# A change to a kernel

A Trainium2 kernel in Tile for eight cores. Each change is traced through the code before it is run; then its result is given, and at the end why.

## The reference

~~~python
import numpy as np
import jax
import jax.numpy as jnp
def _softmax(x, axis=-1):
    return jax.nn.softmax(x, axis=axis)
def _gelu(x):
    return jax.nn.gelu(x, approximate=True)
def _silu(x):
    return jax.nn.silu(x)
def _sigmoid(x):
    return jax.nn.sigmoid(x)
def _layernorm(x, axis=-1, eps=1e-5):
    m = jnp.mean(x, axis=axis, keepdims=True)
    v = jnp.var(x, axis=axis, keepdims=True)
    return (x - m) / jnp.sqrt(v + eps)
def _scatter_add(tgt, idx, src, axis=0):
    return tgt.at[idx].add(src)
def _segment_sum(src, seg, n):
    return jax.ops.segment_sum(src, seg, n)
kernel_name = 'mk_metaformer_d1_conv_nchw256_f18715'
def setup_float32(seed: int = 0):
    np.random.seed(seed)
    _w = jnp.asarray
    def _rec_inputs():
        import jax
        import jax.numpy as jnp
        _gk = jax.random.key(0)
        x = -0.000929 + 1 * jax.random.normal(jax.random.fold_in(_gk, 1), (1, 256, 64, 64), jnp.float32)
        return x
    x = _rec_inputs()
    def _L0_conv_setup():
        import jax, jax.numpy as jnp
        import numpy as np
        N_FEAT = 256
        NUM_HEADS = 8
        EPS = 1e-12
        def _l2norm(t):
            n = jnp.linalg.norm(t, axis=-1, keepdims=True)
            return t / jnp.maximum(n, EPS)
        key = jax.random.key(0)
        k1, k2, k3 = jax.random.split(key, 3)
        b, c, h, w = (1, N_FEAT, 64, 64)
        x = jax.random.normal(k1, (b, c, h, w), dtype=jnp.float32)
        w_qkv = jax.random.normal(k2, (3 * c, c), dtype=jnp.float32) * (1.0 / np.sqrt(c))
        w_proj = jax.random.normal(k3, (c, c), dtype=jnp.float32) * (1.0 / np.sqrt(c))
        temperature = jnp.ones((NUM_HEADS, 1, 1), dtype=jnp.float32)
        return {'x': x, 'w_qkv': w_qkv, 'w_proj': w_proj, 'temperature': temperature}
    _L0_conv_all = _L0_conv_setup()
    _L0_conv_in = {k: v for k, v in _L0_conv_all.items() if k in ('w_qkv', 'w_proj', 'temperature', )}
    del _L0_conv_all
    def _L0_ffn_setup():
        import jax, jax.numpy as jnp
        import numpy as np
        N_EXPERTS = 8
        TOP_K = 2
        key = jax.random.key(0)
        ks = jax.random.split(key, 5)
        B, T, C, E, H = (8, 2048, 256, 8, 682)
        scale = 1.0 / np.sqrt(C)
        return {'x': jax.random.normal(ks[0], (B, T, C), dtype=jnp.float32), 'router_w': jax.random.normal(ks[1], (E, C), dtype=jnp.float32) * scale, 'w1': jax.random.normal(ks[2], (E, H, C), dtype=jnp.float32) * scale, 'w2': jax.random.normal(ks[3], (E, C, H), dtype=jnp.float32) * (1.0 / np.sqrt(H)), 'w3': jax.random.normal(ks[4], (E, H, C), dtype=jnp.float32) * scale}
    _L0_ffn_all = _L0_ffn_setup()
    _L0_ffn_in = {k: v for k, v in _L0_ffn_all.items() if k in ('router_w', 'w1', 'w2', 'w3', )}
    del _L0_ffn_all
    return {
        "x": x,
        "L0_conv_w_qkv": _L0_conv_in["w_qkv"],
        "L0_conv_w_proj": _L0_conv_in["w_proj"],
        "L0_conv_temperature": _L0_conv_in["temperature"],
        "L0_ffn_router_w": _L0_ffn_in["router_w"],
        "L0_ffn_w1": _L0_ffn_in["w1"],
        "L0_ffn_w2": _L0_ffn_in["w2"],
        "L0_ffn_w3": _L0_ffn_in["w3"],
    }
def reference_float32(x, L0_conv_w_qkv, L0_conv_w_proj, L0_conv_temperature, L0_ffn_router_w, L0_ffn_w1, L0_ffn_w2, L0_ffn_w3):
    import jax
    import jax.numpy as jnp
    def _L0_conv_ref(x, w_qkv, w_proj, temperature):
        import jax, jax.numpy as jnp
        import numpy as np
        N_FEAT = 256
        NUM_HEADS = 8
        EPS = 1e-12
        def _l2norm(t):
            n = jnp.linalg.norm(t, axis=-1, keepdims=True)
            return t / jnp.maximum(n, EPS)
        b, c, h, w = x.shape
        heads = temperature.shape[0]
        d = c // heads
        hw = h * w
        xf = x.reshape(b, c, hw)
        qkv = jnp.einsum('oc,bcs->bos', w_qkv, xf)
        qkv = qkv.reshape(b, 3, heads, d, hw)
        q, k, v = (qkv[:, 0], qkv[:, 1], qkv[:, 2])
        q = jnp.swapaxes(q, -2, -1)
        k = jnp.swapaxes(k, -2, -1)
        v = jnp.swapaxes(v, -2, -1)
        q = _l2norm(q)
        k = _l2norm(k)
        attn = jnp.einsum('bhsd,bhtd->bhst', q, k) * temperature[None]
        attn = jax.nn.softmax(attn, axis=-1)
        out = jnp.einsum('bhst,bhtd->bhsd', attn, v)
        out = out.transpose(0, 2, 1, 3).reshape(b, c, h, w)
        out = jnp.einsum('oc,bchw->bohw', w_proj, out)
        return out
    def _L0_ffn_ref(x, router_w, w1, w2, w3):
        import jax, jax.numpy as jnp
        import numpy as np
        N_EXPERTS = 8
        TOP_K = 2
        B, T, C = x.shape
        flat = x.reshape(-1, C)
        logits = flat @ router_w.T
        probs = jax.nn.softmax(logits, axis=-1)
        topk_probs, topk_idx = jax.lax.top_k(probs, TOP_K)
        topk_probs = topk_probs / (jnp.sum(topk_probs, axis=-1, keepdims=True) + 1e-09)
        onehot = jax.nn.one_hot(topk_idx, N_EXPERTS, dtype=flat.dtype)
        gates = jnp.einsum('nk,nke->ne', topk_probs, onehot)
        h1 = jnp.einsum('nc,ehc->neh', flat, w1)
        h3 = jnp.einsum('nc,ehc->neh', flat, w3)
        h = jax.nn.silu(h1) * h3
        y = jnp.einsum('neh,ech->nec', h, w2)
        out = jnp.einsum('ne,nec->nc', gates, y)
        return out.reshape(B, T, C)
    def _gn(v, G=32, eps=1e-5):
        B_, C_, H_, W_ = v.shape
        g = v.reshape(B_, G, C_ // G, H_, W_)
        m = jnp.mean(g, axis=(2, 3, 4), keepdims=True)
        s = jnp.var(g, axis=(2, 3, 4), keepdims=True)
        return ((g - m) / jnp.sqrt(s + eps)).reshape(v.shape)
    def _ln_c(v, eps=1e-6):
        m = jnp.mean(v, axis=1, keepdims=True)
        s = jnp.var(v, axis=1, keepdims=True)
        return (v - m) / jnp.sqrt(s + eps)
    def _ln_t(v, eps=1e-5):
        m = jnp.mean(v, axis=-1, keepdims=True)
        s = jnp.var(v, axis=-1, keepdims=True)
        return (v - m) / jnp.sqrt(s + eps)
    def _to_tokens(v):
        B_, C_, H_, W_ = v.shape
        return v.reshape(B_, C_, H_ * W_).transpose(0, 2, 1)
    def _from_tokens(t, like):
        B_, C_, H_, W_ = like.shape
        return t.transpose(0, 2, 1).reshape(B_, C_, H_, W_)
    x = x + _L0_conv_ref(_ln_c(x), L0_conv_w_qkv, L0_conv_w_proj, L0_conv_temperature)
    t = _to_tokens(x)
    t = t + _L0_ffn_ref(_ln_t(t), L0_ffn_router_w, L0_ffn_w1, L0_ffn_w2, L0_ffn_w3)
    x = _from_tokens(t, x)
    return x
_drawn_inputs = setup_float32
def setup_float32(seed=0):
    import zlib
    import numpy as np
    out = dict(_drawn_inputs(seed))
    spreads = {'L0_conv_temperature': (1.0, 0.2)}
    factors = {}
    for name, (base, spread) in spreads.items():
        noise = np.random.default_rng([zlib.crc32(name.encode()), seed]).standard_normal(out[name].shape)
        drawn = base * np.exp(spread * noise) if base else spread * noise
        out[name] = jnp.asarray(drawn.astype(out[name].dtype))
    for name, factor in factors.items():
        out[name] = (out[name] * factor).astype(out[name].dtype)
    return out
def setup_inputs():
    return {k: jnp.asarray(v).astype(jnp.bfloat16) for k, v in setup_float32(0).items()}
def reference(**inputs):
    out = reference_float32(**{k: v.astype(jnp.float32) for k, v in inputs.items()})
    return jax.tree.map(lambda v: v.astype(jnp.bfloat16), out)
~~~

## The kernel

This version passes the check below. Lines that stand in the diff are not repeated here, as marked.

~~~python
# ... lines 1 to 3 stand in the diff
from concourse.masks import make_identity
F32 = mybir.dt.float32
BF = mybir.dt.bfloat16
# ... lines 7 to 12 stand in the diff
NT = S // P
D = 32
E = 8
H = 682
HP = 768
# ... lines 18 to 26 stand in the diff
    nc = tc.nc
    x = ins["x"]
    w_qkv = ins["L0_conv_w_qkv"]
    w_proj = ins["L0_conv_w_proj"]
    temp = ins["L0_conv_temperature"]
    router = ins["L0_ffn_router_w"]
    w1, w2, w3 = ins["L0_ffn_w1"], ins["L0_ffn_w2"], ins["L0_ffn_w3"]
    out = outs[0]
    pid = nc.partition_id()
    x2 = x.rearrange("b c h w -> (b c) (h w)")
    xv = x2.rearrange("(k p) s -> p k s", p=P)
    xo = x2.rearrange("(k p) (j r) -> p k j r", p=P, r=256)
    ov = out.rearrange("b c h w -> (b c) (h w)").rearrange("(k p) (j r) -> p k j r", p=P, r=256)
    with (
        tc.sbuf_pool(name="const", bufs=1) as const,
# ... lines 42 to 192 stand in the diff
                    tp = ps_m.tile([P, 2, P], BF, name="m")
                    for o in range(2):
                        nc.tensor.transpose(tp[:, o, :], wp_nat[:, o, k * P:(k + 1) * P], ident[:])
                    nc.vector.tensor_copy(wpT[:, k, :], tp[:].rearrange("p o c -> p (o c)"))
                rn32 = small.tile([E, C], F32, name="rn32")
                nc.vector.tensor_copy(rn32[:], r_nat[:])
                tpr = ps_m.tile([P, 2, E], F32, name="m")
                for k in range(2):
                    nc.tensor.transpose(tpr[:, k, :], rn32[:, k * P:(k + 1) * P], ident32[0:E, 0:E])
                nc.vector.tensor_copy(rT[:], tpr[:])
                for wi, wn in enumerate((w1n, w3n)):
                    for k in range(2):
                        tp = ps_m.tile([P, HP], BF, name="m")
                        for t in range(HT):
                            nc.tensor.transpose(tp[:, t * P:(t + 1) * P], wn[:, t, k * P:(k + 1) * P], ident[:])
                        o = (wi * 2 + k) * HP
                        nc.vector.tensor_copy(wmine[:, o:o + HP], tp[:])
                for t0 in range(0, HT, 3):
                    tp = ps_m.tile([P, 3, C], BF, name="m")
                    for t in range(3):
                        for k in range(2):
                            nc.tensor.transpose(tp[:, t, k * P:(k + 1) * P], w2n[:, k, (t0 + t) * P:(t0 + t + 1) * P], ident[:])
                    o = 4 * HP + t0 * C
                    nc.vector.tensor_copy(wmine[:, o:o + 3 * C], tp[:].rearrange("p t c -> p (t c)"))
                with tc.collective(replica_groups=GROUPS, shared_outs=[wex[:]], sems=1) as cc:
# ... lines 218 to 313 stand in the diff
~~~

## The check

Each version is built for the chip and then run in the instruction-level simulator with its race detector on. The run must end, and the outputs must be finite and agree with the reference within bounds. A version can fail by a data race, a semaphore race, a deadlock, NaN or inf, wrong values, a read of memory that it has not written, or a refusal by the build. The simulator fills memory that was never written with NaN and refuses most reads of bytes that still belong to an earlier tile. Tile gives a tile its slot at its first write; tiles of one tag take their slots in the order in which the code first writes them, while other ready work may be reordered; a deadlock over slots is found when the kernel is built. The race detector takes semaphore waits and drains, with what follows from them, as order. Queue order serves between TensorE's matmuls and transposes, except in the row-tile case below; on another engine it does not order a compute instruction's write after an earlier compute instruction's read, whatever the distance. It also counts as data races, when nothing orders them, two engines on one PSUM bank and 32-partition quadrant, reads included; two matmuls from different row tiles of one tiling mode into one bank and quadrant; and two Pool instructions in which different Q7 cores both read or both write the same 16 partitions, the cores being counted from each operand's start partition. A wait on an engine's compute instruction covers its earlier compute instructions. Most reads of SBUF or PSUM bytes last written under another tensor's name are refused, padding included.

## Change 1, to the kernel above

~~~diff
--- before.py
+++ after.py
@@ -1,3 +1,4 @@
+import numpy as np
 import concourse.bass as bass
 import concourse.tile as tile
 from concourse import mybir
@@ -7,6 +8,7 @@
 ALU = mybir.AluOpType
 ACT = mybir.ActivationFunctionType
 AX = mybir.AxisListType
+ONE2 = float(np.frombuffer(np.uint32(0x3F803F80).tobytes(), np.float32)[0])
 P = 128
 C = 256
 S = 4096
@@ -18,9 +20,8 @@
 HT = HP // P
 WF = 4 * HP + HT * C
 GROUPS = [list(range(8))]
-NCH = 4
-JJ = 16 // NCH
-SC = JJ * 256
+CHUNKS = (4, 4, 4, 3, 1)
+GT = 8
 def input_shard_spec():
     return {}
 def kernel(tc, ins, outs):
@@ -42,151 +43,179 @@
         tc.sbuf_pool(name="big", bufs=1) as big,
         tc.sbuf_pool(name="work", bufs=2) as work,
         tc.sbuf_pool(name="small", bufs=2) as small,
+        tc.sbuf_pool(name="pt", bufs=4) as ptp,
+        tc.psum_pool(name="ps_s", bufs=2) as ps_s,
+        tc.psum_pool(name="ps_av", bufs=1) as ps_av,
+        tc.psum_pool(name="ps_h", bufs=2) as ps_h,
+        tc.psum_pool(name="ps_m", bufs=1) as ps_m,
     ):
-        x_sb = big.tile([P, 2, S], BF, name="x_sb")
-        wq_nat = const.tile([96, C], BF, name="wq_nat")
-        for i in range(3):
-            nc.scalar.dma_start(out=wq_nat[i * 32:(i + 1) * 32, :], in_=w_qkv[bass.ds(pid * 32 + i * 256, 32), :])
-        for g in range(4):
-            nc.sync.dma_start(out=x_sb[:, :, g * 1024:(g + 1) * 1024], in_=xv[:, :, g * 1024:(g + 1) * 1024])
-        t_sb = const.tile([P, 1], BF, name="t_sb")
-        nc.gpsimd.dma_start(out=t_sb[:], in_=temp.rearrange("h a b -> h (a b)")[bass.ds(pid, 1), :].broadcast_to([P, 1]))
-        wp_nat = const.tile([P, 2, C], BF, name="wp_nat")
-        nc.scalar.dma_start(out=wp_nat[:], in_=w_proj.rearrange("(k p) c -> p k c", p=P))
-        r_nat = const.tile([E, C], BF, name="r_nat")
-        nc.scalar.dma_start(out=r_nat[:], in_=router[:, :])
+        qx = big.tile([P, S], BF, name="qx")
+        kx = big.tile([P, S], BF, name="kx")
+        vx = big.tile([P, NT, 33], BF, name="vx")
+        wmine = big.tile([P, WF], BF, name="wmine")
         w1n = big.tile([P, HT, C], BF, name="w1n")
         w3n = big.tile([P, HT, C], BF, name="w3n")
         w2n = big.tile([P, 2, HP], BF, name="w2n")
-        HM = 5 * P
-        for wn, w in ((w1n, w1), (w3n, w3)):
-            nc.gpsimd.memset(wn[:, 5, :], 0.0)
-            wsel = w[bass.ds(pid, 1), :, :]
-            nc.sync.dma_start(out=wn[:, 0:5, :], in_=wsel[:, 0:HM, :].rearrange("e (t p) c -> p (e t) c", p=P))
-            nc.sync.dma_start(out=wn[0:H - HM, 5, :], in_=wsel[:, HM:H, :].rearrange("e h c -> (e h) c"))
-        nc.gpsimd.memset(w2n[:, :, H:HP], 0.0)
-        nc.sync.dma_start(out=w2n[:, :, 0:H], in_=w2[bass.ds(pid, 1), :, :].rearrange("e (k p) h -> p (e k) h", p=P))
         xown = big.tile([P, 2, 16, D], BF, name="xown")
-        for k in range(2):
-            nc.scalar.dma_start(out=xown[:, k, :, :], in_=xo[:, k, :, bass.ds(pid * D, D)])
+        ht = big.tile([P, 2, HP], BF, name="ht")
+        wq_nat = const.tile([96, C], BF, name="wq_nat")
+        t_sb = const.tile([P, 1], BF, name="t_sb")
+        tf = const.tile([P, 1], F32, name="tf")
+        wp_nat = const.tile([P, 2, C], BF, name="wp_nat")
+        r_nat = const.tile([E, C], BF, name="r_nat")
         ident = const.tile([P, P], BF, name="ident")
-        make_identity(nc, ident[:])
         ident32 = const.tile([P, P], F32, name="ident32")
-        make_identity(nc, ident32[:])
-        mhalf = const.tile([P, 1], F32, name="mhalf")
-        nc.gpsimd.memset(mhalf[:], -0.5)
-        wall = big.tile([P, 2, 97], BF, name="wall")
+        mhalf = const.tile([P, 3 * GT], F32, name="mhalf")
+        wall = const.tile([P, 2, 97], BF, name="wall")
         onesc = const.tile([P, 1], BF, name="onesc")
-        nc.vector.memset(onesc[:], 1.0)
-        nc.vector.memset(wall[:, :, 96:97], 1.0)
-        qx = big.tile([P, S], BF, name="qx")
-        kx = big.tile([P, S], BF, name="kx")
-        vx = big.tile([P, NT, 33], BF, name="vx")
-        nc.gpsimd.memset(qx[32:64, :], 0.0)
-        nc.gpsimd.memset(qx[64:128, :], 0.0)
-        nc.gpsimd.memset(kx[32:64, :], 0.0)
-        nc.gpsimd.memset(kx[64:128, :], 0.0)
-        nc.gpsimd.memset(kx[32:33, :], 1.0)
-        nc.gpsimd.memset(vx[:, :, 32:33], 1.0)
-        xsq = big.tile([P, 2, S], BF, name="xsq")
+        warm = const.tile([P, 512], BF, name="warm")
+        dum = const.tile([P, 1], F32, name="dum")
         wpT = const.tile([P, 2, C], BF, name="wpT")
         rT = const.tile([P, 2, E], F32, name="rT")
-        wmine = big.tile([P, WF], BF, name="wmine")
-        wex = big.tile([P, E, WF], BF, name="wex")
-        recv = big.tile([P, NCH, E, 2 * JJ * D], BF, name="recv")
-        tf = const.tile([P, 1], F32, name="tf")
-        nc.vector.tensor_copy(tf[:], t_sb[:])
-        with tc.psum_pool(name="pp", bufs=2) as pp:
+        sel4 = const.tile([P, 2, E], F32, name="sel4")
+        fold = const.tile([P, D], F32, name="fold")
+        with tc.sbuf_pool(name="xp", bufs=1) as xp:
+            x_sb = xp.tile([P, 2, S], BF, name="x_sb")
+            xsq = xp.tile([P, 2, S], BF, name="xsq")
+            for i in range(3):
+                nc.scalar.dma_start(out=wq_nat[i * 32:(i + 1) * 32, :], in_=w_qkv[bass.ds(pid * 32 + i * 256, 32), :])
+            cuts = (0, 1024, 2048, 3072, 3584, 4096)
+            for lo, hi in zip(cuts[:-1], cuts[1:]):
+                nc.sync.dma_start(out=x_sb[:, :, lo:hi], in_=xv[:, :, lo:hi])
+            make_identity(nc, ident[:])
+            nc.gpsimd.dma_start(out=t_sb[:], in_=temp.rearrange("h a b -> h (a b)")[bass.ds(pid, 1), :].broadcast_to([P, 1]))
+            nc.sync.dma_start(out=wp_nat[:], in_=w_proj.rearrange("(k p) c -> p k c", p=P))
+            nc.sync.dma_start(out=r_nat[:], in_=router[:, :])
+            HM = 5 * P
+            for wn, w in ((w1n, w1), (w3n, w3)):
+                nc.gpsimd.memset(wn[:, 5, :], 0.0)
+                wsel = w[bass.ds(pid, 1), :, :]
+                nc.sync.dma_start(out=wn[:, 0:5, :], in_=wsel[:, 0:HM, :].rearrange("e (t p) c -> p (e t) c", p=P))
+                nc.sync.dma_start(out=wn[0:H - HM, 5, :], in_=wsel[:, HM:H, :].rearrange("e h c -> (e h) c"))
+            nc.sync.dma_start(out=w2n[:, :, 0:H], in_=w2[bass.ds(pid, 1), :, :].rearrange("e (k p) h -> p (e k) h", p=P))
+            for k in range(2):
+                nc.sync.dma_start(out=xown[:, k, :, :], in_=xo[:, k, :, bass.ds(pid * D, D)])
+            nc.vector.memset(warm[:], 0.0)
+            nc.vector.memset(dum[:], 1.0)
+            nc.vector.memset(onesc[:], 1.0)
+            nc.vector.memset(wall[:, :, 96:97], 1.0)
+            nc.vector.memset(vx[:, :, 32:33], 1.0)
+            nc.scalar.activation(dum[:], dum[:], ACT.Sqrt)
+            nc.gpsimd.memset(mhalf[:], -0.5)
+            for r in (slice(32, 64), slice(64, 128)):
+                nc.gpsimd.memset(qx[r, :].bitcast(F32), 0.0)
+                nc.vector.memset(kx[r, :].bitcast(F32), 0.0)
+            nc.gpsimd.memset(kx[32:33, :].bitcast(F32), ONE2)
+            wps = ps_m.tile([P, 512], F32, name="m")
+            for i in range(16):
+                nc.tensor.matmul(wps[:], lhsT=warm[:, 0:P], rhs=warm[:], start=True, stop=True)
             wsum = small.tile([96, 1], F32, name="wsum")
             nc.vector.reduce_sum(wsum[:], wq_nat[:], axis=AX.X)
             wmean = small.tile([96, 1], F32, name="wmean")
             nc.vector.tensor_scalar(out=wmean[:], in0=wsum[:], scalar1=1.0 / C, scalar2=None, op0=ALU.mult)
             wcen = small.tile([96, C], BF, name="wcen")
             nc.vector.tensor_scalar(out=wcen[:], in0=wq_nat[:], scalar1=wmean[:], scalar2=None, op0=ALU.subtract)
+            wtp = ps_av.tile([P, 2, 96], BF, name="wtp", tag="av")
             for k in range(2):
-                tp = pp.tile([P, 512], BF, name="tp", tag="tq")
-                nc.tensor.transpose(tp[:, 0:96], wcen[:, k * P:(k + 1) * P], ident[0:96, 0:96])
-                nc.vector.tensor_copy(wall[:, k, 0:96], tp[:, 0:96])
-            NG = 4
-            TG = NT // NG
-            for g in range(NG):
-                sl = slice(g * 1024, (g + 1) * 1024)
-                nc.vector.tensor_tensor(out=xsq[:, 0, sl], in0=x_sb[:, 0, sl], in1=x_sb[:, 0, sl], op=ALU.mult)
-                nc.scalar.activation(xsq[:, 1, sl], x_sb[:, 1, sl], ACT.Square)
-                ps = pp.tile([P, 2, 4, 128], F32, name="qkv")
-                for i in range(TG):
-                    t = g * TG + i
-                    o = ps[:, i // 4, i % 4, :]
-                    ts = slice(t * P, (t + 1) * P)
-                    for k in range(2):
-                        nc.tensor.matmul(o[:, 0:97], lhsT=x_sb[:, k, ts], rhs=wall[:, k, :], start=(k == 0 and i % 4 == 0), stop=(k == 1), skip_group_check=True)
-                    for k in range(2):
-                        nc.tensor.matmul(o[:, 97:98], lhsT=xsq[:, k, ts], rhs=onesc[:], start=False, stop=(k == 1), skip_group_check=True)
-                pv = ps.rearrange("p a b f -> p (a b) f")
-                st = small.tile([P, 3, TG], F32, name="st")
-                sqt = work.tile([P, TG, 64], F32, name="sqt")
-                nc.scalar.activation(sqt[:], pv[:, :, 0:64], ACT.Square)
-                nc.vector.reduce_sum(st[:, 1:3, :].rearrange("p a t -> p t a"), sqt[:].rearrange("p t (a d) -> p t a d", a=2), axis=AX.X)
-                sm = small.tile([P, TG, 2], F32, name="sm")
-                nc.vector.tensor_scalar(out=sm[:], in0=pv[:, :, 96:98], scalar1=1.0 / C, scalar2=None, op0=ALU.mult)
-                m2 = small.tile([P, TG], F32, name="m2")
+                nc.tensor.transpose(wtp[:, k, :], wcen[:, k * P:(k + 1) * P], ident[0:96, 0:96])
+            nc.vector.tensor_copy(wall[:, :, 0:96], wtp[:])
+            nc.vector.tensor_copy(tf[:], t_sb[:])
+            for lo, hi in zip(cuts[:-1], cuts[1:]):
+                nc.vector.tensor_tensor(out=xsq[:, 0, lo:hi], in0=x_sb[:, 0, lo:hi], in1=x_sb[:, 0, lo:hi], op=ALU.mult)
+                nc.scalar.activation(xsq[:, 1, lo:hi], x_sb[:, 1, lo:hi], ACT.Square)
+            xr = x_sb[:].rearrange("p k (h c j) -> p k j h c", j=16, h=2)
+            xqr = xsq[:].rearrange("p k (h c j) -> p k j h c", j=16, h=2)
+            def qkv_group(g):
+                tl = slice(g * GT, (g + 1) * GT)
+                gp = [ps_h.tile([P, 4, P], F32, name="h") for _ in range(2)]
+                sqt = work.tile([P, GT, 2, 32], F32, name="sqt")
+                n2 = small.tile([P, GT, 2], F32, name="n2")
+                sm = small.tile([P, GT, 2], F32, name="sm")
+                for b in range(2):
+                    bl = slice(b * 4, b * 4 + 4)
+                    for i in range(4):
+                        t = g * GT + b * 4 + i
+                        for k in range(2):
+                            nc.tensor.matmul(gp[b][:, i, 0:97], lhsT=xr[:, k, t // 2, t % 2, :], rhs=wall[:, k, :], start=(k == 0 and i == 0), stop=(k == 1), skip_group_check=True)
+                        for k in range(2):
+                            nc.tensor.matmul(gp[b][:, i, 97:98], lhsT=xqr[:, k, t // 2, t % 2, :], rhs=onesc[:], start=False, stop=(k == 1), skip_group_check=True)
+                    nc.scalar.activation(sqt[:, bl, :, :], gp[b][:, :, 0:64].rearrange("p i (a d) -> p i a d", a=2), ACT.Square)
+                    nc.vector.tensor_scalar(out=sm[:, bl, :], in0=gp[b][:, :, 96:98], scalar1=1.0 / C, scalar2=None, op0=ALU.mult)
+                    nc.vector.reduce_sum(n2[:, bl, :], sqt[:, bl, :, :], axis=AX.X)
+                m2 = small.tile([P, GT], F32, name="m2")
                 nc.vector.tensor_tensor(out=m2[:], in0=sm[:, :, 0], in1=sm[:, :, 0], op=ALU.mult)
-                var = small.tile([P, TG], F32, name="var")
+                var = small.tile([P, GT], F32, name="var")
                 nc.vector.tensor_tensor(out=var[:], in0=sm[:, :, 1], in1=m2[:], op=ALU.subtract)
-                nc.vector.tensor_scalar(out=var[:], in0=var[:], scalar1=0.0, scalar2=1e-6, op0=ALU.max, op1=ALU.add)
-                nc.vector.reciprocal(st[:, 0, :], var[:])
-                sr = small.tile([P, 3, TG], F32, name="sr")
-                nc.scalar.activation(sr[:], st[:], ACT.Sqrt)
-                nf = small.tile([P, 2, TG], F32, name="nf")
+                nf = small.tile([P, GT, 3], F32, name="nf")
+                nc.vector.tensor_scalar(out=nf[:, :, 2], in0=var[:], scalar1=0.0, scalar2=1e-6, op0=ALU.max, op1=ALU.add)
+                nc.vector.scalar_tensor_tensor(out=nf[:, :, 0:2], in0=nf[:, :, 2:3].broadcast_to([P, GT, 2]), scalar=1e-24, in1=n2[:], op0=ALU.mult, op1=ALU.max)
+                f = small.tile([P, GT, 3], F32, name="f")
+                if g == 0:
+                    rf = small.tile([P, GT, 3], F32, name="rf")
+                    nc.vector.reciprocal(rf[:], nf[:])
+                    nc.scalar.activation(f[:], rf[:], ACT.Sqrt)
+                    nc.scalar.activation(dum[:], f[:, 0, 0:1], ACT.Exp, scale=0.0)
+                else:
+                    nc.gpsimd.tensor_tensor(out=f[:].rearrange("p i a -> p (i a)"), in0=nf[:].rearrange("p i a -> p (i a)"), in1=mhalf[:], op=ALU.pow)
+                qk = work.tile([P, 2, GT, 32], BF, name="qk")
                 for a in range(2):
-                    nc.vector.tensor_tensor(out=nf[:, a, :], in0=sr[:, 1 + a, :], in1=sr[:, 0, :], op=ALU.mult)
-                nc.vector.tensor_scalar(out=nf[:], in0=nf[:], scalar1=1e-12, scalar2=None, op0=ALU.max)
-                rf = small.tile([P, 2, TG], F32, name="rf")
-                nc.vector.reciprocal(rf[:], nf[:])
-                fq = small.tile([P, 2, TG], F32, name="fq")
-                nc.vector.scalar_tensor_tensor(out=fq[:, 0, :], in0=rf[:, 0, :], scalar=tf[:], in1=sr[:, 0, :], op0=ALU.mult, op1=ALU.mult)
-                nc.vector.tensor_tensor(out=fq[:, 1, :], in0=rf[:, 1, :], in1=sr[:, 0, :], op=ALU.mult)
-                qk = work.tile([P, TG, 64], BF, name="qk")
-                for a in range(2):
-                    nc.vector.tensor_tensor(out=qk[:, :, a * 32:(a + 1) * 32], in0=pv[:, :, a * 32:(a + 1) * 32],
-                                            in1=fq[:, a, :].unsqueeze(2).broadcast_to([P, TG, 32]), op=ALU.mult)
-                nc.vector.tensor_tensor(out=vx[:, g * TG:(g + 1) * TG, 0:32], in0=pv[:, :, 64:96],
-                                        in1=sr[:, 0, :].unsqueeze(2).broadcast_to([P, TG, 32]), op=ALU.mult)
-                tq = pp.tile([32, 1024], BF, name="tq", tag="tq")
-                tk = pp.tile([32, 1024], BF, name="tk")
-                for i in range(TG):
-                    nc.tensor.transpose(tq[:, i * P:(i + 1) * P], qk[:, i, 0:32], ident[:])
-                    nc.tensor.transpose(tk[:, i * P:(i + 1) * P], qk[:, i, 32:64], ident[:])
-                nc.vector.tensor_copy(
-                    qx[0:32, :].rearrange("d (j c) -> d c j", j=16)[:, g * 64:(g + 1) * 64, :],
-                    tq[:].rearrange("d (c j) -> d c j", j=16))
-                nc.scalar.copy(kx[0:32, sl], tk[:])
-        with (
-            tc.psum_pool(name="ps_s", bufs=2) as ps_s,
-            tc.psum_pool(name="ps_av", bufs=1) as ps_av,
-            tc.psum_pool(name="ps_h", bufs=1) as ps_h,
-            tc.psum_pool(name="ps_m", bufs=1) as ps_m,
-            tc.sbuf_pool(name="pt", bufs=4) as ptp,
-        ):
-            def attention(cb):
-                av = ps_av.tile([P, 2 * JJ, 33], F32, name="av")
-                for t in range(NT):
-                    sp = ps_s.tile([P, SC], F32, name="sp")
-                    for hh in range(SC // 512):
-                        o = cb * SC + hh * 512
-                        nc.tensor.matmul(sp[:, hh * 512:(hh + 1) * 512], lhsT=kx[:, t * P:(t + 1) * P], rhs=qx[:, o:o + 512], start=True, stop=True)
-                    pt = ptp.tile([P, SC], BF, name="pt")
+                    for b in range(2):
+                        bl = slice(b * 4, b * 4 + 4)
+                        nc.vector.tensor_tensor(out=qk[:, a, bl, :], in0=gp[b][:, :, a * 32:a * 32 + 32], in1=f[:, bl, a:a + 1].broadcast_to([P, 4, 32]), op=ALU.mult)
+                tq = ps_m.tile([P, GT * P], BF, name="m")
+                for i in range(GT):
+                    nc.tensor.transpose(tq[0:32, i * P:(i + 1) * P], qk[:, 0, i, :], ident[:])
+                cl = slice(g * GT * P, (g + 1) * GT * P)
+                if g == 0:
+                    nc.scalar.activation(qx[0:32, cl], tq[0:32, :], ACT.Copy, scale=tf[0:32])
+                    tk = ps_av.tile([P, GT * P], BF, name="tk", tag="av")
+                else:
+                    nc.vector.tensor_scalar(out=qx[0:32, cl], in0=tq[0:32, :], scalar1=tf[0:32], scalar2=None, op0=ALU.mult)
+                    tk = ps_m.tile([P, GT * P], BF, name="m")
+                for i in range(GT):
+                    nc.tensor.transpose(tk[0:32, i * P:(i + 1) * P], qk[:, 1, i, :], ident[:])
+                nc.vector.tensor_copy(kx[0:32, cl], tk[0:32, :])
+                for b in range(2):
+                    bl = slice(b * 4, b * 4 + 4)
+                    nc.vector.tensor_tensor(out=vx[:, g * GT + b * 4:g * GT + b * 4 + 4, 0:32], in0=gp[b][:, :, 64:96], in1=f[:, bl, 2:3].broadcast_to([P, 4, 32]), op=ALU.mult)
+            for g in range(NT // GT):
+                qkv_group(g)
+        make_identity(nc, ident32[:])
+        nc.gpsimd.memset(w2n[:, :, H:HP], 0.0)
+        nc.gpsimd.memset(sel4[:], 0.0)
+        for q in range(2):
+            for i in range(4):
+                nc.gpsimd.memset(sel4[i * 32:(i + 1) * 32, q, 4 * q + i:4 * q + i + 1], 0.5)
+        nc.gpsimd.tensor_tensor(out=fold[:], in0=ident32[:, 0:32], in1=ident32[:, 32:64], op=ALU.add)
+        nc.gpsimd.tensor_tensor(out=fold[:], in0=fold[:], in1=ident32[:, 64:96], op=ALU.add)
+        nc.gpsimd.tensor_tensor(out=fold[:], in0=fold[:], in1=ident32[:, 96:128], op=ALU.add)
+        nc.gpsimd.memset(ht[:, :, H:HP], 0.0)
+        with tc.sbuf_pool(name="big2", bufs=1) as big2:
+            wex = big2.tile([P, E, WF], BF, name="wex")
+            def attention(j0, nr):
+                sc = nr * 256
+                tb = max(1, 1024 // sc)
+                av = ps_av.tile([P, 2 * nr, 33], F32, name="av")
+                for t in range(0, NT, tb):
+                    sp = ps_s.tile([P, tb, sc], F32, name="sp")
+                    for b in range(tb):
+                        for h0 in range(0, sc, 512):
+                            w = min(512, sc - h0)
+                            o = j0 * 256 + h0
+                            nc.tensor.matmul(sp[:, b, h0:h0 + w], lhsT=kx[:, (t + b) * P:(t + b + 1) * P], rhs=qx[:, o:o + w], start=True, stop=True)
+                    pt = ptp.tile([P, tb, sc], BF, name="pt")
                     nc.scalar.activation(pt[:], sp[:], ACT.Exp)
-                    for s in range(2 * JJ):
-                        nc.tensor.matmul(av[:, s, :], lhsT=pt[:, s * P:(s + 1) * P], rhs=vx[:, t, :],
-                                         start=(t == 0 and s == 0), stop=(t == NT - 1), skip_group_check=True)
-                rc = small.tile([P, 2 * JJ], F32, name="rc")
+                    for b in range(tb):
+                        for s in range(2 * nr):
+                            nc.tensor.matmul(av[:, s, :], lhsT=pt[:, b, s * P:(s + 1) * P], rhs=vx[:, t + b, :],
+                                             start=(t + b == 0 and s == 0), stop=(t + b == NT - 1), skip_group_check=True)
+                rc = small.tile([P, 2 * nr], F32, name="rc")
                 nc.vector.reciprocal(rc[:], av[:, :, 32])
-                a_sb = work.tile([P, 2, JJ, D], BF, name="a_sb")
+                a_sb = work.tile([P, 2, nr, D], BF, name="a_sb")
                 for half in range(2):
                     nc.vector.tensor_tensor(
                         out=a_sb[:, half, :, :], in0=av[:].rearrange("p (j h) d -> p j h d", h=2)[:, :, half, 0:32],
-                        in1=rc[:].rearrange("p (j h) -> p j h", h=2)[:, :, half].unsqueeze(2).broadcast_to([P, JJ, 32]), op=ALU.mult)
+                        in1=rc[:].rearrange("p (j h) -> p j h", h=2)[:, :, half].unsqueeze(2).broadcast_to([P, nr, 32]), op=ALU.mult)
                 return a_sb
             def weights_prep():
                 for k in range(2):
@@ -218,96 +247,163 @@
                     (sem,) = cc.sems
                     inc = cc.remote_dma_broadcast_einops(wex[:], wmine[:], remote_sem=sem, repeat="R p f -> S p R f")
                     cc.wait_inc(sem, inc, acquire=[wex[:]])
-            def ffn(cb, a_sb):
-                tok = slice(cb * JJ, (cb + 1) * JJ)
-                x1 = ps_m.tile([P, C], F32, name="m")
+            def norm_route(pm, tag, lhs_a, lhs_x, n, x1name):
+                def pt_(shape, dt=F32):
+                    return pm.tile(shape, dt, name="m", tag=tag)
+                x1 = pt_([P, C])
                 for half in range(2):
-                    nc.tensor.matmul(x1[:], lhsT=a_sb[:, half, :, :].rearrange("p j d -> p (j d)"), rhs=wpT[:, half, :], start=(half == 0), stop=False, skip_group_check=True)
-                for k in range(2):
-                    nc.tensor.matmul(x1[:, k * P:(k + 1) * P], lhsT=xown[:, k, tok, :].rearrange("p j d -> p (j d)"), rhs=ident[:], start=False, stop=(k == 1), skip_group_check=True)
+                    nc.tensor.matmul(x1[0:n, :], lhsT=lhs_a(half), rhs=wpT[:, half, :], start=(half == 0), stop=False, skip_group_check=True)
+                for k in range(2):
+                    nc.tensor.matmul(x1[0:n, k * P:(k + 1) * P], lhsT=lhs_x(k), rhs=ident[:], start=False, stop=(k == 1), skip_group_check=True)
                 bs = small.tile([P, 6], F32, name="bs")
-                nc.vector.bn_stats(bs[:], x1[:])
+                nc.vector.bn_stats(bs[0:n], x1[0:n, :])
                 mv = small.tile([P, 2], F32, name="mv")
-                nc.vector.bn_aggr(mv[:], bs[:])
-                acc = work.tile([P, C], F32, name="acc")
-                nc.vector.tensor_copy(acc[:], x1[:])
+                nc.vector.bn_aggr(mv[0:n], bs[0:n])
+                acc = work.tile([P, C], F32, name=x1name)
+                nc.vector.tensor_copy(acc[0:n], x1[0:n, :])
                 ve = small.tile([P, 1], F32, name="ve")
-                nc.vector.tensor_scalar(out=ve[:], in0=mv[:, 1:2], scalar1=1e-5, scalar2=None, op0=ALU.add)
+                nc.vector.tensor_scalar(out=ve[0:n], in0=mv[0:n, 1:2], scalar1=1e-5, scalar2=None, op0=ALU.add)
                 rs = small.tile([P, 1], F32, name="rs")
-                nc.gpsimd.tensor_tensor(out=rs[:], in0=ve[:], in1=mhalf[:], op=ALU.pow)
+                nc.gpsimd.tensor_tensor(out=rs[0:n], in0=ve[0:n], in1=mhalf[0:n, 0:1], op=ALU.pow)
                 tt = work.tile([P, C], F32, name="tt")
-                nc.vector.tensor_scalar(out=tt[:], in0=acc[:], scalar1=mv[:, 0:1], scalar2=rs[:], op0=ALU.subtract, op1=ALU.mult)
-                tps = ps_m.tile([P, 2, P], F32, name="m")
-                for k in range(2):
-                    nc.tensor.transpose(tps[:, k, :], tt[:, k * P:(k + 1) * P], ident32[:])
+                nc.vector.tensor_scalar(out=tt[0:n], in0=acc[0:n], scalar1=mv[0:n, 0:1], scalar2=rs[0:n], op0=ALU.subtract, op1=ALU.mult)
+                tps = pt_([P, 2, P])
+                for k in range(2):
+                    nc.tensor.transpose(tps[:, k, 0:n], tt[0:n, k * P:(k + 1) * P], ident32[0:n, 0:n])
                 tc32 = work.tile([P, 2, P], F32, name="tc32")
-                nc.vector.tensor_copy(tc32[:], tps[:])
+                nc.vector.tensor_copy(tc32[:, :, 0:n], tps[:, :, 0:n])
                 tcb = work.tile([P, 2, P], BF, name="tcb")
-                nc.vector.tensor_copy(tcb[:], tc32[:])
-                lg = ps_m.tile([P, E], F32, name="m")
-                for k in range(2):
-                    nc.tensor.matmul(lg[:], lhsT=tc32[:, k, :], rhs=rT[:, k, :], start=(k == 0), stop=(k == 1))
+                nc.vector.tensor_copy(tcb[:, :, 0:n], tc32[:, :, 0:n])
+                lg = pt_([P, E])
+                for k in range(2):
+                    nc.tensor.matmul(lg[0:n], lhsT=tc32[:, k, 0:n], rhs=rT[:, k, :], start=(k == 0), stop=(k == 1))
                 l = small.tile([P, E], F32, name="l")
-                nc.vector.tensor_copy(l[:], lg[:])
+                nc.vector.tensor_copy(l[0:n], lg[0:n])
                 mx = small.tile([P, 8], F32, name="mx")
-                nc.vector.max(mx[:], l[:])
+                nc.vector.max(mx[0:n], l[0:n])
                 ls = small.tile([P, E], F32, name="ls")
-                nc.vector.tensor_scalar(out=ls[:], in0=l[:], scalar1=mx[:, 0:1], scalar2=None, op0=ALU.subtract)
+                nc.vector.tensor_scalar(out=ls[0:n], in0=l[0:n], scalar1=mx[0:n, 0:1], scalar2=None, op0=ALU.subtract)
                 ex = small.tile([P, E], F32, name="ex")
                 zz = small.tile([P, 1], F32, name="zz")
-                nc.scalar.activation(ex[:], ls[:], ACT.Exp, accum_out=zz[:])
+                nc.scalar.activation(ex[0:n], ls[0:n], ACT.Exp, accum_out=zz[0:n])
                 em = small.tile([P, E], F32, name="em")
                 s2 = small.tile([P, 1], F32, name="s2")
-                nc.vector.scalar_tensor_tensor(out=em[:], in0=l[:], scalar=mx[:, 1:2], in1=ex[:], op0=ALU.is_ge, op1=ALU.mult, accum_out=s2[:])
+                nc.vector.scalar_tensor_tensor(out=em[0:n], in0=l[0:n], scalar=mx[0:n, 1:2], in1=ex[0:n], op0=ALU.is_ge, op1=ALU.mult, accum_out=s2[0:n])
                 den = small.tile([P, 1], F32, name="den")
-                nc.vector.scalar_tensor_tensor(out=den[:], in0=zz[:], scalar=1e-9, in1=s2[:], op0=ALU.mult, op1=ALU.add)
+                nc.vector.scalar_tensor_tensor(out=den[0:n], in0=zz[0:n], scalar=1e-9, in1=s2[0:n], op0=ALU.mult, op1=ALU.add)
                 rd = small.tile([P, 1], F32, name="rd")
-                nc.vector.reciprocal(rd[:], den[:])
+                nc.vector.reciprocal(rd[0:n], den[0:n])
                 gt = small.tile([P, E], F32, name="gt")
-                nc.vector.tensor_scalar(out=gt[:], in0=em[:], scalar1=rd[:], scalar2=None, op0=ALU.mult)
+                nc.vector.tensor_scalar(out=gt[0:n], in0=em[0:n], scalar1=rd[0:n], scalar2=None, op0=ALU.mult)
+                return acc, tcb, gt
+            def ffn(j0, nr, a_sb):
+                tok = slice(j0, j0 + nr)
+                n = nr * D
+                acc, tcb, gt = norm_route(
+                    ps_m, "m", lambda half: a_sb[:, half, :, :].rearrange("p j d -> p (j d)"),
+                    lambda k: xown[:, k, tok, :].rearrange("p j d -> p (j d)"), n, "acc")
+                ti = 2 if n > 64 else 3
                 for e in range(E):
                     y = ps_m.tile([P, C], F32, name="m")
-                    for hf in range(2):
-                        h1 = ps_h.tile([P, 3, P], F32, name="h1")
-                        h3 = ps_h.tile([P, 3, P], F32, name="h3")
-                        for i in range(3):
-                            hs = (hf * 3 + i) * P
+                    for t0 in range(0, HT, ti):
+                        hh = ps_h.tile([P, 2, ti, n], F32, name="h")
+                        for a in range(2):
+                            for i in range(ti):
+                                for k in range(2):
+                                    o = (2 * a + k) * HP + (t0 + i) * P
+                                    nc.tensor.matmul(hh[:, a, i, :], lhsT=wex[:, e, o:o + P], rhs=tcb[:, k, 0:n], start=(k == 0), stop=(k == 1))
+                        th = work.tile([P, ti, n], F32, name="th")
+                        nc.scalar.activation(th[:], hh[:, 0, :, :], ACT.Tanh, scale=0.5)
+                        u = work.tile([P, ti, n], F32, name="u")
+                        nc.vector.scalar_tensor_tensor(out=u[:], in0=th[:], scalar=1.0, in1=hh[:, 0, :, :], op0=ALU.add, op1=ALU.mult)
+                        hT = work.tile([P, ti, n], BF, name="hT", bufs=3)
+                        nc.vector.scalar_tensor_tensor(out=hT[:], in0=u[:], scalar=0.5, in1=hh[:, 1, :, :], op0=ALU.mult, op1=ALU.mult)
+                        for i in range(ti):
+                            o = 4 * HP + (t0 + i) * C
+                            nc.tensor.matmul(y[0:n, :], lhsT=hT[:, i, :], rhs=wex[:, e, o:o + C], start=(t0 + i == 0), stop=(t0 + i == HT - 1))
+                    nc.vector.scalar_tensor_tensor(out=acc[0:n], in0=y[0:n, :], scalar=gt[0:n, e:e + 1], in1=acc[0:n], op0=ALU.mult, op1=ALU.add)
+                fo = ps_m.tile([P, 2, n], F32, name="m")
+                for k in range(2):
+                    nc.tensor.transpose(fo[:, k, :], acc[0:n, k * P:(k + 1) * P], ident32[0:n, 0:n])
+                osb = work.tile([P, 2 * n], BF, name="osb")
+                nc.vector.tensor_copy(osb[:], fo[:].rearrange("p k t -> p (k t)"))
+                recv = work.tile([P, E, 2 * n], BF, name="recv")
+                with tc.collective(replica_groups=GROUPS, shared_outs=[recv[:]], sems=1) as cc:
+                    (sem,) = cc.sems
+                    inc = cc.remote_dma_broadcast_einops(recv[:], osb[:], remote_sem=sem, repeat="R p f -> S p R f")
+                    cc.wait_inc(sem, inc, acquire=[recv[:]])
+                fin = work.tile([P, 2, nr, E, D], BF, name="fin")
+                for k in range(2):
+                    nc.gpsimd.tensor_copy(fin[:, k, :, :, :], recv[:].rearrange("p r (k j d) -> p k j r d", k=2, j=nr)[:, k, :, :, :])
+                nc.sync.dma_start(out=ov[:, :, tok, :], in_=fin[:].rearrange("p k j r d -> p k j (r d)"))
+            def ffn_tail(j, a_sb):
+                a4 = work.tile([P, 2, 4, D], BF, name="a4")
+                x4 = work.tile([P, 2, 4, D], BF, name="x4")
+                for k in range(2):
+                    nc.vector.tensor_copy(x4[:, k, :, :], xown[:, k, j, :].unsqueeze(1).broadcast_to([P, 4, D]))
+                    nc.vector.tensor_copy(a4[:, k, :, :], a_sb[:, k, 0, :].unsqueeze(1).broadcast_to([P, 4, D]))
+                acc, tcb, gt = norm_route(
+                    ps_av, "av", lambda half: a4[:, half, :, :].rearrange("p i d -> p (i d)"),
+                    lambda k: x4[:, k, :, :].rearrange("p i d -> p (i d)"), P, "acct")
+                gm = small.tile([P, 2, E], F32, name="gm")
+                nc.vector.tensor_tensor(out=gm[:], in0=sel4[:], in1=gt[:].unsqueeze(1).broadcast_to([P, 2, E]), op=ALU.mult)
+                gs = small.tile([P, 2], F32, name="gs")
+                nc.vector.reduce_sum(gs[:], gm[:], axis=AX.X)
+                hts = []
+                for q in range(2):
+                    h1 = ps_s.tile([P, 1024], F32, name="h1t", tag="sp")
+                    h3 = ps_s.tile([P, 1024], F32, name="h3t", tag="sp")
+                    for hx, b in ((h1, 0), (h3, 2)):
+                        for n0, n1 in ((0, 512), (512, H)):
                             for k in range(2):
-                                o = k * HP + hs
-                                nc.tensor.matmul(h1[:, i, :], lhsT=wex[:, e, o:o + P], rhs=tcb[:, k, :], start=(k == 0), stop=(k == 1))
-                        for i in range(3):
-                            hs = (hf * 3 + i) * P
-                            for k in range(2):
-                                o = (2 + k) * HP + hs
-                                nc.tensor.matmul(h3[:, i, :], lhsT=wex[:, e, o:o + P], rhs=tcb[:, k, :], start=(k == 0), stop=(k == 1))
-                        th = work.tile([P, 3, P], F32, name="th")
-                        nc.scalar.activation(th[:], h1[:], ACT.Tanh, scale=0.5)
-                        u = work.tile([P, 3, P], F32, name="u")
-                        nc.vector.scalar_tensor_tensor(out=u[:], in0=th[:], scalar=1.0, in1=h1[:], op0=ALU.add, op1=ALU.mult)
-                        hT = work.tile([P, 3, P], BF, name="hT")
-                        nc.vector.scalar_tensor_tensor(out=hT[:], in0=u[:], scalar=0.5, in1=h3[:], op0=ALU.mult, op1=ALU.mult)
-                        for i in range(3):
-                            o = 4 * HP + (hf * 3 + i) * C
-                            nc.tensor.matmul(y[:], lhsT=hT[:, i, :], rhs=wex[:, e, o:o + C], start=(hf == 0 and i == 0), stop=(hf == 1 and i == 2))
-                    nc.vector.scalar_tensor_tensor(out=acc[:], in0=y[:], scalar=gt[:, e:e + 1], in1=acc[:], op0=ALU.mult, op1=ALU.add)
-                fo = ps_m.tile([P, 2, P], F32, name="m")
-                for k in range(2):
-                    nc.tensor.transpose(fo[:, k, :], acc[:, k * P:(k + 1) * P], ident32[:])
-                osb = work.tile([P, 2 * JJ * D], BF, name="osb")
-                nc.vector.tensor_copy(osb[:], fo[:].rearrange("p k t -> p (k t)"))
-                rv = recv[:, cb, :, :]
-                with tc.collective(replica_groups=GROUPS, shared_outs=[rv], sems=1) as cc:
+                                for i in range(4):
+                                    o = (b + k) * HP
+                                    nc.tensor.matmul(hx[i * D:(i + 1) * D, n0:n1], lhsT=tcb[:, k, 0:D], rhs=wex[:, 4 * q + i, o + n0:o + n1],
+                                                     start=(k == 0), stop=(k == 1), tile_position=(0, i * D))
+                    th = work.tile([P, H], F32, name="tht")
+                    nc.scalar.activation(th[:], h1[:, 0:H], ACT.Tanh, scale=0.5)
+                    u = work.tile([P, H], F32, name="ut")
+                    nc.vector.scalar_tensor_tensor(out=u[:], in0=th[:], scalar=1.0, in1=h1[:, 0:H], op0=ALU.add, op1=ALU.mult)
+                    nc.vector.scalar_tensor_tensor(out=ht[:, q, 0:H], in0=u[:], scalar=gs[:, q:q + 1], in1=h3[:, 0:H], op0=ALU.mult, op1=ALU.mult)
+                    hp = ps_h.tile([P, HT, P], BF, name="hp", tag="h")
+                    for t in range(HT):
+                        nc.tensor.transpose(hp[:, t, :], ht[:, q, t * P:(t + 1) * P], ident[:])
+                    hs = work.tile([P, HT, P], BF, name="hst")
+                    nc.vector.tensor_copy(hs[:], hp[:])
+                    hts.append(hs)
+                y = ps_av.tile([P, C], F32, name="m", tag="av")
+                for q in range(2):
+                    for t in range(HT):
+                        for i in range(4):
+                            o = 4 * HP + t * C
+                            nc.tensor.matmul(y[i * D:(i + 1) * D, :], lhsT=hts[q][:, t, i * D:(i + 1) * D], rhs=wex[:, 4 * q + i, o:o + C],
+                                             start=(q == 0 and t == 0), stop=(q == 1 and t == HT - 1), tile_position=(0, i * D))
+                ys = work.tile([P, C], F32, name="ys")
+                nc.vector.scalar_tensor_tensor(out=ys[:], in0=acc[:], scalar=0.25, in1=y[:], op0=ALU.mult, op1=ALU.add)
+                fo = ps_av.tile([P, C], F32, name="m", tag="av")
+                nc.tensor.matmul(fo[0:D, :], lhsT=fold[:], rhs=ys[:], start=True, stop=True)
+                osb = work.tile([D, C], BF, name="osbt")
+                nc.vector.tensor_copy(osb[:], fo[0:D, :])
+                recv = work.tile([D, E, C], BF, name="recvt")
+                with tc.collective(replica_groups=GROUPS, shared_outs=[recv[:]], sems=1) as cc:
                     (sem,) = cc.sems
-                    inc = cc.remote_dma_broadcast_einops(rv, osb[:], remote_sem=sem, repeat="R p f -> S p R f")
-                    cc.wait_inc(sem, inc, acquire=[rv])
-                fin = work.tile([P, 2, JJ, E, D], BF, name="fin")
-                for k in range(2):
-                    nc.gpsimd.tensor_copy(fin[:, k, :, :, :], rv.rearrange("p r (k j d) -> p k j r d", k=2, j=JJ)[:, k, :, :, :])
-                nc.sync.dma_start(out=ov[:, :, tok, :], in_=fin[:].rearrange("p k j r d -> p k j (r d)"))
-            prev = attention(0)
+                    inc = cc.remote_dma_broadcast_einops(recv[:], osb[:], remote_sem=sem, repeat="R p f -> S p R f")
+                    cc.wait_inc(sem, inc, acquire=[recv[:]])
+                ft = ps_av.tile([P, 2, E, D], BF, name="m", tag="av")
+                for k in range(2):
+                    for r in range(E):
+                        nc.tensor.transpose(ft[:, k, r, :], recv[:, r, k * P:(k + 1) * P], ident[0:D, 0:D])
+                fin = work.tile([P, 2, E * D], BF, name="fint")
+                nc.vector.tensor_copy(fin[:], ft[:].rearrange("p k r d -> p k (r d)"))
+                nc.sync.dma_start(out=ov[:, :, j, :], in_=fin[:])
+            j0s = [sum(CHUNKS[:i]) for i in range(len(CHUNKS))]
+            prev = attention(0, CHUNKS[0])
             weights_prep()
-            for cb in range(1, NCH):
-                nxt = attention(cb)
-                ffn(cb - 1, prev)
-                prev = nxt
-            ffn(NCH - 1, prev)
+            last = len(CHUNKS) - 1
+            for c in range(1, last + 1):
+                nxt = attention(j0s[c], CHUNKS[c])
+                if c < last:
+                    ffn(j0s[c - 1], CHUNKS[c - 1], prev)
+                    prev = nxt
+            ffn(j0s[last - 1], CHUNKS[last - 1], prev)
+            ffn_tail(j0s[last], nxt)
~~~

### Trace

1. The hunks in diff order:
 - Header: `ONE2`, `CHUNKS = (4, 4, 4, 3, 1)` and `GT = 8` replace `NCH`, `JJ` and `SC`.
 - Pools: all PSUM pools open for the whole kernel. `x_sb` and `xsq` move to `xp`, which closes before `big2` holds `wex`.
 - Fills: `qx` and `kx` memset through F32 views; new `sel4`, `fold`, `ht`, `warm`, `dum`.
 - QKV: `qkv_group` over 4 groups of 8 tiles, token order permuted, with `gp` on tag "h", `tq` on "m", and `tk` on "av" or "m".
 - `attention(j0, nr)`: widths 1024, 768 and 256.
 - `norm_route` and `ffn`: partition count n; `recv` moves into the work pool.
 - `ffn_tail`: the last 32 tokens, column tiles, tags "av", "sp" and "h".

2. PSUM space. `sp` is [P,1024] F32, 4 KiB, two banks, times 2 buffers = 4. "av" is one bank: `av` 8·33·4 = 1056 B, `tk` 2048 B. "h" is two banks: `gp` 4·128·4 = 2048 B, `hh` 2·2·128·4 = 2048 B, `hp` 1536 B. "m" is one bank: 512 F32. The total is 4+1+2+1 = 8, exactly the eight banks.

3. SBUF space, bytes per partition.
 - `big`: 8192·2 + 2112 + 9216 + 3·3072 + 2048 + 3072 = 42048.
 - `wex`: 8·4608·2 = 73728, more than the 32768 of `xp` that it replaces.
 - work: 33920·2 plus three `hT` of 576 = 69568.
 - `pt`: 8192. small: about 5312. const: about 5760.
 - The sum is 204608, against about 212992 usable. It fits with about 8 KiB spare.

4. Token order. `"p k (h c j) -> p k j h c"` with j=16, h=2 gives s = 2048h + 16c + j. Tile t takes j = t//2, h = t%2.
 - t=0 fills positions 0..127 with tokens 16c. t=17 takes j=8, h=1 and fills 2176..2303 = 8·256+128+c. t=31 takes j=15, h=1.
 - The old code placed token s at (s%16)·256 + s//16, and s//16 = 128h + c, so `qx` is unchanged. `kx` and `vx` share one permutation, over which the softmax sum is invariant. Attention's (j h) split still holds.

5. Norm factors. `nf[:, :, 2]` = var + 1e-6, and `nf[:, :, 0:2]` = max(1e-24·ve, n2). Raised to -0.5 this gives 1/max(|q'|, 1e-12·sqrt(ve)), the reference's q scale after its layer norm; the third is the v scale. Group 0 uses reciprocal then Sqrt, the others `ALU.pow` on Pool with `mhalf` [P,24], all SBUF. Temperature enters once, as `tf[0:32]`. Inputs are positive, so no NaN starts here.

6. `gp` accumulation. Only k==0, i==0 carries start, which clears the bank's bits. For i=1 and i=3 and for column 97, bits are clear at the first matmul, so it overwrites and k=1 adds. That is the Trainium skill's PSUM idiom of one first matmul per bank with disjoint columns. Columns 98..127 are never read. ACT's Square and Vector's `sm` read one bank; Tile serializes two engines on the same bank of one tile.

7. Does row 32 of `kx` hold garbage? `ONE2` is 0x3F803F80, two bf16 ones, written after Vector's zero of rows 32:64 in the same tile, a tracked cross-engine WAW. Rows 0:32 come from `tk` for all 4096 columns, and `qx` rows 32:128 are zero. Every one of the 128 contracted rows is written and finite.

8. Slots in QKV. "m" goes `wps`, then `tq`, then `tk`: `tq` is read into `qx` before `tk` is first written for g>0. In g=0 `tk` takes "av" after `wtp` was copied to `wall`. `gp` of group g+1 waits for the `vx` writes of group g, which need nothing later. No cycle forms.

9. Attention widths. nr=4: tb=1, two 512-column matmuls. nr=3: 512 then 256, offset 512 starting the second bank. nr=1: tb=4, each b at 1024 B steps, two complete start-stop groups per bank. t runs 0..28 by 4; the last `t + b` is 31 and carries stop. `j0s` = 0,4,8,12,15; the final query columns are 3840..4095. `a_sb` has two buffers and at most two are live.

10. `ffn` with n=96: all reads use 0:n or tiles shaped with n, and ti=2 divides 6. `y` on "m" is read by the `acc` update before the next e. `recv` is [P,8,192], fully filled by eight `osb` of 192.

11. Can a peer write `wex` over a live `x_sb`, or `recv` of chunk 2 over chunk 0's slot? Both are named in `shared_outs`, so the collective is the first writer and takes the slot only after the old tile's readers, and a peer must wait for this core's ready signal. All `wmine` columns are written: 4·768 + 6·256 = 4608.

12. `ffn_tail` indices. `a4` and `x4` repeat 32 tokens four times. Column tiles `(0, i*D)` share row tile 0, so writes into different quadrants of one bank are not a row-tile conflict. Columns 0:512 and 512:682 are separate banks, each quadrant starting at k==0. `ht` columns 682..767 were zeroed, so t=5 reads written data; `w2n`'s padding is zeroed before `weights_prep`. `gs` carries 0.5·gate of expert 4q+i. `fold` sums four quadrants, and 0.25·acc summed four times restores acc. `ft` yields pixels 32r+d at j=15, as `ov[:, :, j, :]` needs. Each Vector operation has at most one PSUM tensor.

13. Tail slots. On "av": `x1`, `tps`, `lg`, `y`, `fo`, `ft`, each evacuated before the next. `h1t` and `h3t` take both "sp" slots, freed by `ht` before q=1. Both `hst` tiles fit in two buffers. No slot waits on a later one.

14. Pool cores. `memset(sel4[:], 0.0)` puts partitions 32..47 on core 2; `memset(sel4[i * 32:(i + 1) * 32, ...], 0.5)` with i=1 starts at 32, so core 0 writes there. The bytes overlap, and the Trainium skill says consecutive Pool instructions are no barrier between cores. Is a wait placed? Both are accesses of one tile, and Tile tracks WAW and generates every semaphore; nothing sits in a critical section. That should close it, though whether the wait is kept for one engine is not printed. The `qx` memsets touch partitions disjoint from each other, and `fold` and the pow operations start at 0; against Pool operations with another start partition, such as the `sel4` memsets at 32, 64 and 96 before `fold`, they too need to be ordered.

15. Weighed: shapes, banks, bytes and algebra close. The riskiest new access is the `sel4` partial memset after the full one on other Q7 cores, closed by Tile's WAW tracking on `sel4`; next is `wex` over `x_sb`, closed by `shared_outs=[wex[:]]`. A data race at `sel4` would be the first failure if that wait is missing. The forecast is that the version passes.

Verdict before the run: it passes the check (chance of passing: 73 in 100).

### Result

The version passed the check.

## Why change 1 passed

A near version gave wrong values:

~~~text
AssertionError: relative error 1.002790e-01 > 2e-2
assert 0.10027904371628694 < 0.02
~~~

From that version to this one:

~~~diff
--- before.py
+++ after.py
@@ -89,4 +89,5 @@
             HM = 5 * P
             for wn, w in ((w1n, w1), (w3n, w3)):
+                nc.gpsimd.memset(wn[:, 5, :], 0.0)
                 wsel = w[bass.ds(pid, 1), :, :]
                 nc.sync.dma_start(out=wn[:, 0:5, :], in_=wsel[:, 0:HM, :].rearrange("e (t p) c -> p (e t) c", p=P))
@@ -181,6 +182,4 @@
                 qkv_group(g)
         make_identity(nc, ident32[:])
-        for wn in (w1n, w3n):
-            nc.gpsimd.memset(wn[:, 5, :], 0.0)
         nc.gpsimd.memset(w2n[:, :, H:HP], 0.0)
         nc.gpsimd.memset(sel4[:], 0.0)
~~~

The fragile place is the padding of `w1n` and `w3n`. Tile 5 holds hidden rows 640 to 767, but only H - HM = 682 - 640 = 42 are real. `nc.gpsimd.memset(wn[:, 5, :], 0.0)` writes all 128 partitions; `nc.sync.dma_start(out=wn[0:H - HM, 5, :], ...)` then fills partitions 0 to 41.

The two writes overlap. Tile tracks write-after-write in the order of the code, so the DMA lands last: 42 loaded rows, 86 zero rows.

The near version placed the memset after the `qkv_group` loop, so after those DMAs in the code. The same tracking then makes the zeros land last, and no race is reported. The 42 loaded rows are erased in both weights before the transposes into `wmine` read `wn[:, t, k * P:(k + 1) * P]`. Those hidden units give silu(0)·0 = 0 on every expert, so their share of the output is missing: finite values, relative error 0.1003 against 2e-2. The diff between the versions moves only this memset, which ties the message to it.

`nc.gpsimd.memset(w2n[:, :, H:HP], 0.0)` may stand late, because its DMA writes only columns `0:H`.

On a chip. No chip run of this version is shown, and a pass in the simulator leaves that open.

The trace in hindsight. The forecast was right, but no step examined the `wn[:, 5, :]` memset against its DMA; step 12 checked padding only for `ht` and `w2n`. Step 3 is false in "three `hT` of 576": n is 128 or 96 and ti is always 2, so the largest is 2·128·2 = 512. Its "33920" is likewise high: with `th` and `u` at 1024 each the work tiles sum to 33664, so work is 67328 + 1536 = 68864, not 69568, and step 3's total is 203904, not 204608; the space still fits. Step 11's "a peer must wait for this core's ready signal" rests on the builder, not a printed line. The pass settles in the simulator step 14's doubt over the `sel4` wait.

To carry over. When a zero fill of padding moves relative to a load of the same tile, compare their byte ranges: if they overlap, the fill must come before the load in the code, because Tile keeps whichever order is written.
